# A change to a kernel

A Trainium2 kernel in raw Bass. Each change is traced through the code before it is run; then its result is given, and at the end why.

## The inputs

From the reference program:

~~~python
kernel_name = 'mk_seq_postln_d1_jaxref_r4_e8e808'
_drawn_inputs = setup_inputs
def setup_inputs(seed: int=0):
    np.random.seed(seed)
    _w = jnp.asarray
    def _L0_attn_setup():
        import jax, jax.numpy as jnp
        import numpy as np
        N_EMBD = 256
        N_HEAD = 16
        HEAD_SIZE = 64
        LN_EPS = 0.001
        key = jax.random.key(seed)
        ks = jax.random.split(key, 7)
        B, S, D, H, E = (4, 512, N_EMBD, N_HEAD, HEAD_SIZE)
        x = jax.random.normal(ks[0], (B, S, D), dtype=jnp.float32)
        scale = 1.0 / np.sqrt(D)
        Wq = jax.random.normal(ks[1], (H, D, E), dtype=jnp.float32) * scale
        Wk = jax.random.normal(ks[2], (H, D, E), dtype=jnp.float32) * scale
        Wv = jax.random.normal(ks[3], (H, D, E), dtype=jnp.float32) * scale
        Wo = jax.random.normal(ks[4], (H * E, D), dtype=jnp.float32) * scale
        gamma = jnp.ones((D,), dtype=jnp.float32)
        beta = jnp.zeros((D,), dtype=jnp.float32)
        return {'x': x, 'Wq': Wq, 'Wk': Wk, 'Wv': Wv, 'Wo': Wo, 'gamma': gamma, 'beta': beta}
    _L0_attn_in = _L0_attn_setup()
    def _L0_ffn_setup():
        import jax, jax.numpy as jnp
        import numpy as np
        DIM = 256
        HIDDEN = 768
        SCALE = 1.0 / 127.0
        def _dequant(w_int, dtype):
            return w_int.astype(dtype) * jnp.asarray(SCALE, dtype)
        key = jax.random.key(seed)
        k_x, k_g, k_u, k_d = jax.random.split(key, 4)
        x = jax.random.normal(k_x, (4, 512, DIM), dtype=jnp.float32)
        w_gate = jax.random.randint(k_g, (HIDDEN, DIM), -127, 128, dtype=jnp.int32)
        w_up = jax.random.randint(k_u, (HIDDEN, DIM), -127, 128, dtype=jnp.int32)
        w_down = jax.random.randint(k_d, (DIM, HIDDEN), -127, 128, dtype=jnp.int32)
        return {'x': x, 'w_gate': w_gate, 'w_up': w_up, 'w_down': w_down}
    _L0_ffn_in = _L0_ffn_setup()
    _d = {'L0_attn_x': _L0_attn_in['x'], 'L0_attn_Wq': _L0_attn_in['Wq'], 'L0_attn_Wk': _L0_attn_in['Wk'], 'L0_attn_Wv': _L0_attn_in['Wv'], 'L0_attn_Wo': _L0_attn_in['Wo'], 'L0_attn_gamma': _L0_attn_in['gamma'], 'L0_attn_beta': _L0_attn_in['beta'], 'L0_ffn_w_gate': _L0_ffn_in['w_gate'], 'L0_ffn_w_up': _L0_ffn_in['w_up'], 'L0_ffn_w_down': _L0_ffn_in['w_down']}
    _x0 = _d['L0_attn_x']
    _d['L0_attn_x'] = jax.random.normal(jax.random.fold_in(jax.random.key(seed), 1), (4, 1024, 256), dtype=_x0.dtype)
    del _x0
    return _d
def setup_inputs(seed=0):
    import zlib
    import numpy as np
    out = dict(_drawn_inputs(seed))
    spreads = {'L0_attn_gamma': (1.0, 0.2), 'L0_attn_beta': (0.0, 0.1)}
    factors = {}
    for name, (base, spread) in spreads.items():
        noise = np.random.default_rng([zlib.crc32(name.encode()), seed]).standard_normal(out[name].shape)
        drawn = base * np.exp(spread * noise) if base else spread * noise
        out[name] = jnp.asarray(drawn.astype(out[name].dtype))
    for name, factor in factors.items():
        out[name] = (out[name] * factor).astype(out[name].dtype)
    return out
~~~

## The kernel

This version passes the check below. Parts that the changes do not touch are left out, as marked.

~~~python
import concourse.bass as bass
from concourse import mybir
from collections import namedtuple
from contextlib import ExitStack
F32 = mybir.dt.float32
F32R = mybir.dt.float32r
BF16 = mybir.dt.bfloat16
I32 = mybir.dt.int32
ALU = mybir.AluOpType
ACT = mybir.ActivationFunctionType
AX = mybir.AxisListType
P = 128
B, S, D = 4, 1024, 256
H, E = 16, 64
HID = 768
KD = D // P
QH = 4
NQ = H // QH
NIT = B * NQ
TT = S // P
CH = 512
NH6 = HID // P
LN_EPS_ATTN = 1e-3
LN_EPS = 1e-5
SCALE = float(E) ** -0.5
WSCALE = 1.0 / 127.0
MASKED = -1e30
STEPS = [(i, c) for c in range(S // CH) for i in range(4 * (c + 1))]
NS = len(STEPS)
NST = QH * NS
CHUNKS = [(j, c) for j in range(TT) for c in range(j // 4 + 1)]
NC = len(CHUNKS)
NMX = QH * (NC + 1)
LAG = 3
RING = 4
def step_cols(i, c):
    lo = max(0, P * i - CH * c)
    return min(lo, CH - 2 * P), lo
RING_ORDER = ([("c", 0, k) for k in range(NC)] + [("t", 0, 0)] + [("c", 1, k) for k in range(NC)]
              + [("c", 2, 0), ("t", 1, 0)] + [("c", 2, k) for k in range(1, NC)]
              + [("c", 3, k) for k in range(3)] + [("t", 2, 0)] + [("c", 3, k) for k in range(3, NC)] + [("t", 3, 0)])
RING_AT = {e: n for n, e in enumerate(RING_ORDER)}
MAX_AT = {s: (2 + s // NS, s % NS) for s in range(2 * NS)}
MAX_NEXT_AT = {36 + k: k for k in range(NC)}
MAX1_BY_PROJ, MAX1_BY_V = [[0], [1], [2], [3]], [[4], [5, 6, 7], [8, 9], [10, 11]]
MAXT_AT = {1: 1, 14: 2, 26: 3}
WO_AT = [2, 3, 5, 6]
PROJ_AT = [27, 28, 30, 32]
STAGE_AT = [5, 11, 17, 20]
COPY_AT = {12 * n + 7: (n, 0) for n in range(QH)} | {12 * n + 15: (n, 1) for n in range(QH - 1)}
RECIP_AT = {12 * n + 20: n for n in range(QH - 1)}
NORM_AT = 40
def tail_at(ln1, ln1r, ln1n, aff, add, ln2r, x1, tr, rounds, ln3):
    return dict(LN1=ln1, LN1R=ln1r, LN1N=ln1n, AFF=aff, ADD=add, LN2R=ln2r, X1=x1, TR=tr, X1S=tr + 1,
                UP=rounds, GATE=[a + 1 for a in rounds], HS=[a + 2 for a in rounds], DOWN=[a + 5 for a in rounds],
                Y2=[a + 6 for a in rounds], LN3=ln3, LN3R=ln3 + 1, OUT=ln3 + 2)
STEADY = tail_at(0, 1, 2, 4, 5, 6, 8, 12, [14, 21, 35], 42)
LAST_A = tail_at(0, 1, 2, 4, 5, 6, 8, 12, [14, 21, 28], 35)
LAST_B = tail_at(1, 2, 3, 5, 7, 8, 10, 27, [28, 35, 42], 48)
TAIL_LAG = NQ + 1
XTRA = NIT - TAIL_LAG
LO_VECTOR = 3
Tail = namedtuple("Tail", "yt xt x1h x1l th hh hl st mv rs bk")
def build(nc, xT, x, wqkv, wo, wg, wu, wd, gamma, beta, out, yscr, rscr):
    ctx = ExitStack()
    with ctx:
        def sb(name, shape, dt=F32):
            return ctx.enter_context(nc.sbuf_tensor(name, shape, dt))
        def sem(name):
            return ctx.enter_context(nc.semaphore(name))
        raw = sb("raw", [P, S])
        xh, xl = sb("xh", [P, KD, S], F32R), sb("xl", [P, KD, S], F32R)
        WC = 3 * QH * E
        wh, wl = sb("wh", [P, KD, WC], F32R), sb("wl", [P, KD, WC], F32R)
        Q1, Q2 = sb("Q1", [P, QH, S], F32R), sb("Q2", [P, QH, S], F32R)
        K1, K2 = sb("K1", [P, QH, S], F32R), sb("K2", [P, QH, S], F32R)
        VW = 3 * E
        VH, VL = sb("VH", [P, TT, 2, VW], F32R), sb("VL", [P, TT, 2, VW], F32R)
        pe_ = sb("probs", [P, 2, CH])
        ph, pl = sb("probs_hi", [P, RING, CH], F32R), sb("probs_lo", [P, RING, CH], F32R)
        HT = sb("heads_T", [P, 2, S])
        rsum = sb("row_sums", [P, S])
        RB = sb("recip_bc", [P, S])
        S64, R64 = sb("sums64", [E, S // E]), sb("recip64", [E, S // E])
        mp = sb("max_part", [P, 2, NC])
        M8 = sb("neg_max8", [TT, 2, P], F32R)
        WoS = sb("wo_quad", [P, 2, D])
        y = sb("y", [P, TT, D])
        Wg, Wu, Wd = sb("w_gate", [P, KD, HID], F32R), sb("w_up", [P, KD, HID], F32R), sb("w_down", [P, NH6, D], F32R)
        y_tail, x_tail = sb("y_tail", [P, 2, D]), sb("x_tail", [P, 2, D])
        x1h, x1l = sb("x1T_hi", [P, KD, 2 * P], F32R), sb("x1T_lo", [P, KD, 2 * P], F32R)
        th, hh, hl = sb("tanh_h", [P, 2, 2 * P]), sb("h_hi", [P, 2, 2 * P], F32R), sb("h_lo", [P, 2, 2 * P], F32R)
        th_x = sb("tanh_extra", [P, 2, 2 * P])
        gm, bt = sb("gamma_bc", [P, D]), sb("beta_bc", [P, D])
        st, mv, rs = sb("bn_st", [P, NQ + 1, 2, 6]), sb("mean_var", [P, NQ + 1, 2, 2]), sb("rstd", [P, NQ + 1, 2])
        halves, eps_attn, eps_ln = sb("minus_half", [P, 2]), sb("eps_attn", [P, 2]), sb("eps_ln", [P, 2])
        carrier = sb("carrier", [1, 1])
        identf, identb = sb("ident_f", [P, P]), sb("ident_b", [P, P], BF16)
        maskS = sb("mask_keys_free", [P, P], BF16)
        maskT = sb("mask_queries_free", [P, 2 * P], BF16)
        mraw = th[:, :, :].rearrange("p a b -> p (a b)")
        bank = [ctx.enter_context(nc.psum_tensor(f"bank{i}", [P, CH], F32)) for i in range(8)]
        misc, mxb, stb, pvb = bank[0:2], bank[2:4], bank[4:6], bank[6:8]
        def tail_set(g, bufs, bk):
            return Tail(*bufs, st[:, g, :, :], mv[:, g, :, :], rs[:, g, :], bk)
        def carved(X, n):
            flat = X[:, :, :].rearrange("p a b -> p (a b)")
            return [flat[:, CH * k:CH * k + CH].rearrange("p (a b) -> p a b", a=2) for k in range(n)]
        def halved(X):
            return [X[:, CH * k:CH * k + CH].rearrange("p (a b) -> p a b", a=2) for k in range(2)]
        T = [tail_set(0, [y_tail, x_tail, x1h, x1l, th, hh, hl], misc)]
        xts = [*halved(rsum), y_tail]
        ths = [pe_[:, 0, :].rearrange("p (a b) -> p a b", a=2), pe_[:, 1, :].rearrange("p (a b) -> p a b", a=2), th_x]
        for g, (X, bk) in enumerate(((Q1, mxb), (Q2, stb), (K1, pvb))):
            c = carved(X, 4)
            T.append(tail_set(g + 1, [None, xts[g], c[0], c[1], ths[g], c[2], c[3]], bk))
        c = carved(xh, 4)
        T.append(tail_set(NQ, [*halved(raw), c[0], c[1], th_x, c[2], c[3]], mxb))
        EXTRA = NQ
        def rows_of(g, final):
            return y[:, 2 * g:2 * g + 2, :] if final else T[g].yt[:, :, :]
        raw_loaded = sem("raw_loaded")
        qk_dup = [sem("qk_dup0"), sem("qk_dup1")]
        max_row = [sem(f"max_row{n}") for n in range(QH)]
        sums_loaded, recip_stored, recip_bc = sem("sums_loaded"), sem("recip_stored"), sem("recip_bc_loaded")
        wo_loaded, y_stored, y_inited = sem("wo_loaded"), sem("y_stored"), sem("y_inited")
        tail_loaded = [sem(f"tail_loaded{g}") for g in range(NQ + 1)]
        out_stored = sem("out_stored")
        ffn_raw, consts_loaded = sem("ffn_raw_loaded"), sem("consts_loaded")
        const_step, const_b = sem("const_step"), sem("const_bf16")
        buf_init = sem("buffers_initialised")
        ffn_w = sem("ffn_weights_ready")
        raw_hi, raw_split = sem("raw_hi_done"), sem("raw_split_done")
        proj_mm, proj_hi, proj_lo = sem("proj_mm"), sem("proj_hi"), sem("proj_lo")
        v_mm, v_hi, v_lo = sem("v_mm"), sem("v_hi"), sem("v_lo")
        mx_mm, mx_read, mx_comb = sem("max_scores"), sem("max_read"), sem("max_combined")
        st_mm, exp_done, hi_done, pv_mm = sem("scores_mm"), sem("exp_done"), sem("probs_hi_done"), sem("pv_mm")
        lo_dve, lo_pool = sem("probs_lo_vector"), sem("probs_lo_pool")
        ht_copied, recip_done, ht_norm = sem("heads_copied"), sem("recip_done"), sem("heads_normed")
        wo_mm, y_added = sem("wo_mm"), sem("y_added")
        tdve, tpool = [sem(f"tail_dve{g}") for g in range(NQ + 1)], [sem(f"tail_pool{g}") for g in range(NQ + 1)]
        tact, tpe = [sem(f"tail_act{g}") for g in range(NQ + 1)], [sem(f"tail_pe{g}") for g in range(NQ + 1)]
        def started(v):
            assert isinstance(v, int) or v.min_val > 0, "a register's value has to be positive"
            return not isinstance(v, int) or v > 0
        DV = {k: n + 1 for n, k in enumerate(
            ["st1a", "st1b", "mv1a", "mv1b", "n1a", "n1b", "add", "st2a", "st2b", "mv2a", "mv2b", "x1a", "x1b", "x1lo"]
            + [f"{k}{r}" for r in range(3) for k in ("tg", "h", "hh", "y2")]
            + ["st3a", "st3b", "mv3a", "mv3b", "oa", "ob"])}
        PL = {k: n + 1 for n, k in enumerate(
            ["xb", "e1", "r1", "gam", "e2", "r2", "hl0", "hl1", "hl2", "e3", "r3"])}
        AC = {k: n + 1 for n, k in enumerate(["x1hi", "tanh0", "tanh1", "tanh2"])}
        PEC = {k: n + 1 for n, k in enumerate(["tr", "g0", "u0", "d0", "g1", "u1", "d1", "g2", "u2", "d2"])}
        ND, NP, NA, NPE = len(DV), len(PL), len(AC), len(PEC)
        def lo_of(it, s):
            if s < 0:
                it, s = it - 1, s + NST
            if s % LO_VECTOR == LO_VECTOR - 1:
                return lo_dve, NST // LO_VECTOR * it + s // LO_VECTOR + 1
            return lo_pool, (NST - NST // LO_VECTOR) * it + s - s // LO_VECTOR + 1
        def finals(g):
            return XTRA if g == 0 else 0
        block = ctx.enter_context(nc.Block())
        @block.sync
        def _(sp):
            def bits(ap):
                return ap.bitcast(F32)
            def load_piece(nxt, p, seq_b, quad):
                if started(4 * nxt + p):
                    sp.wait_ge(raw_split, 4 * nxt + p)
                if not isinstance(nxt, int):
                    sp.wait_ge(raw_loaded, 1)
                if p < KD:
                    src = xT[bass.ds(seq_b, 1), p, :, :].rearrange("o p n -> (o p) n")
                    sp.dma_start(raw[:, :], src).then_inc(raw_loaded, 16)
                else:
                    src = wqkv[bass.ds(quad, 1), p - KD, :, :].rearrange("o p n -> (o p) n")
                    sp.dma_start(raw[:, 0:WC], src).then_inc(raw_loaded, 16)
            def dup(it, pair):
                a, b = 2 * pair, 2 * pair + 1
                sp.wait_ge(proj_hi, 16 * it + 8 * pair + 4)
                sp.dma_start(bits(Q1[E:P, a, :]), bits(Q1[0:E, a, :])).then_inc(qk_dup[pair], 16)
                sp.dma_start(bits(Q1[0:E, b, :]), bits(Q1[E:P, b, :])).then_inc(qk_dup[pair], 16)
                sp.wait_ge(proj_hi, 16 * it + 8 * pair + 8)
                sp.dma_start(bits(K2[0:E, a, :]), bits(K1[0:E, a, :])).then_inc(qk_dup[pair], 16)
                sp.dma_start(bits(K2[E:P, b, :]), bits(K1[E:P, b, :])).then_inc(qk_dup[pair], 16)
            def max_to_row(it, n):
                if isinstance(it, int) and it == 0:
                    sp.wait_ge(buf_init, 14)
                sp.wait_ge(mx_read, NMX * it + RING_AT["t", n, 0] + 1)
                row = E if n % 2 == 0 else 0
                sp.dma_start(bits(Q2[row:row + 1, n, :]).rearrange("o (j q) -> o j q", j=TT), bits(M8[:, n % 2, :]))\
                    .then_inc(max_row[n], 16)
            def sums(it, n):
                sp.wait_ge(ht_copied, 2 * QH * it + 2 * n + 2)
                row = E if n % 2 == 0 else 0
                sp.dma_start(S64[:, :], rsum[row:row + 1, :].rearrange("o (a b) -> o a b", a=E)).then_inc(sums_loaded, 16)
            def recips(it, n):
                k = QH * it + n
                sp.wait_ge(recip_done, k + 1)
                sp.dma_start(rscr[n:n + 1, :].rearrange("o (a b) -> (o a) b", a=E), R64[:, :]).then_inc(recip_stored, 16)
                sp.wait_ge(recip_stored, 16 * (k + 1))
                rows = slice(0, E) if n % 2 == 0 else slice(E, P)
                sp.dma_start(RB[rows, :], rscr[n:n + 1, :].partition_broadcast(E).rearrange("e o n -> e (o n)")
                             ).then_inc(recip_bc, 16)
            def y_turn(b):
                if not (isinstance(b, int) and b == 0):
                    sp.wait_ge(y_added, 16 * b)
                    sp.wait_ge(raw_loaded, 1)
                    sp.dma_start(yscr.rearrange("(t p) d -> p t d", p=P), y[:, :, :]).then_inc(y_stored, 16)
                    sp.wait_ge(y_stored, 16 * b)
                    sp.wait_ge(raw_loaded, 1)
                if not (isinstance(b, int) and b == B):
                    src = x[bass.ds(b, 1), :, :].rearrange("o (t p) d -> p (o t) d", p=P)
                    sp.dma_start(y[:, :, :], src).then_inc(y_inited, 16)
            def x_load(tt, g):
                src = x.rearrange("b (j t p) d -> (b j) p t d", p=P, t=2)[bass.ds(tt, 1)]
                sp.dma_start(T[g].xt[:, :, :], src.rearrange("o p t d -> (o p) t d")).then_inc(tail_loaded[g], 16)
            def tail_load(tt, g=0):
                if g == 0:
                    sp.wait_ge(out_stored, 16 * (tt + 1))
                    sp.wait_ge(raw_loaded, 1)
                else:
                    sp.wait_ge(raw_split, 4 * NIT)
                sp.dma_start(T[g].yt[:, :, :], yscr.rearrange("(j t p) d -> j p t d", p=P, t=2)[bass.ds(tt % NQ, 1)]
                             .rearrange("o p t d -> (o p) t d")).then_inc(tail_loaded[g], 16)
                x_load(tt, g)
            def tail_store(tt, n, g=0, final=False):
                sp.wait_ge(tdve[g], ND * n + DV["ob"])
                sp.wait_ge(raw_loaded, 1)
                dst = out.rearrange("b (j t p) d -> (b j) p t d", p=P, t=2)[bass.ds(tt, 1)]
                sp.dma_start(dst.rearrange("o p t d -> (o p) t d"), rows_of(g, final)).then_inc(out_stored, 16)
            def iteration(it, first=False, turn=None, tail=False, last=False):
                nxt = it + 1
                if tail:
# ... lines 236 to 301 left out
        def _(pe):
            mm, tr = nc.tensor.matmul, nc.tensor.transpose
            def proj(it, pair, u, first=False, y_at=0, tail=False):
                n = 8 * it + 4 * pair + u
                if pair == 0 and u == 0 and not first:
                    pe.wait_ge(v_lo, 8 * it)
                    if started(y_at):
                        pe.wait_ge(y_added, y_at)
                    if tail:
                        pe.wait_ge(tdve[0], ND * (it - 1 - TAIL_LAG) + DV["y21"])
                if pair == 0 and u == 0:
                    pe.wait_ge(raw_split, 4 * (it + 1))
                if u >= 2 or pair == 1:
                    pe.wait_ge(proj_lo, 2 * n - 2)
                if pair == 1 and u == 0 and started(NST // LO_VECTOR * it):
                    pe.wait_ge(lo_dve, NST // LO_VECTOR * it)
                c, kind = u % 2, u // 2
                col = kind * QH * E + pair * 2 * E
                terms = [(wh, xh), (wh, xl), (wl, xh)]
                for k in range(KD):
                    for t, (a, b) in enumerate(terms):
                        last = mm(misc[u % 2][:, :], a[:, k, col:col + 2 * E], b[:, k, CH * c:CH * c + CH],
                                  start=(k == 0 and t == 0), stop=(k == KD - 1 and t == 2))
                last.then_inc(proj_mm, 1)
            def v_unit(it, u):
                if u < 2:
                    pe.wait_ge(proj_lo, 16 * it + 14 + 2 * u)
                else:
                    pe.wait_ge(v_lo, 8 * it + 2 * u - 2)
                col = 2 * QH * E
                for t in range(2):
                    tok = P * (2 * u + t)
                    n = 0
                    for k in range(KD):
                        for a, b in ((xh, wh), (xl, wh), (xh, wl)):
                            last = mm(misc[u % 2][:, 2 * P * t:2 * P * t + 2 * P], a[:, k, tok:tok + P],
                                      b[:, k, col:col + QH * E], start=(n == 0), stop=(n == 3 * KD - 1))
                            n += 1
                last.then_inc(v_mm, 1)
            def wo_unit(wi, u, alone=False):
                if u == 0:
                    pe.wait_ge(ht_norm, 2 * (wi + 1))
                    pe.wait_ge(wo_loaded, 16 * (wi + 1))
                if u < 2 and not alone:
                    pe.wait_ge(v_lo, 8 * wi + 14 + 2 * u)
                if u >= 2:
                    pe.wait_ge(y_added, 4 * wi + u - 1)
                for t in range(2):
                    tok = P * (2 * u + t)
                    for r in range(2):
                        last = mm(misc[u % 2][:, D * t:D * t + D], HT[:, r, tok:tok + P], WoS[:, r, :],
                                  start=(r == 0), stop=(r == 1))
                last.then_inc(wo_mm, 1)
            def max_chunk(it, n, k):
                e = RING_AT["c", n, k]
                if started(NMX * it + e - 1):
                    pe.wait_ge(mx_read, NMX * it + e - 1)
                j, c = CHUNKS[k]
                width = min(CH, P * (j + 1) - CH * c)
                diag = P * j - CH * c
                masked = diag < CH
                last = mm(mxb[e % 2][:, 0:width], Q1[:, n, P * j:P * j + P], K1[:, n, CH * c:CH * c + width],
                          start=True, stop=not masked)
                if masked:
                    last = mm(mxb[e % 2][:, diag:diag + P], identb[:, :], maskS[:, :], start=False, stop=True)
                last.then_inc(mx_mm, 1)
            def max_transpose(it, n):
                e = RING_AT["t", n, 0]
                pe.wait_ge(mx_read, NMX * it + e - 1)
                pe.wait_ge(mx_comb, QH * it + n + 1)
                tr(mxb[e % 2][0:TT, 0:P], mp[:, n % 2, 0:TT], identf[:, :]).then_inc(mx_mm, 1)
            def scores(it, s):
                n, (i, c) = s // NS, STEPS[s % NS]
                if started(NST * it + s - 1):
                    pe.wait_ge(hi_done, NST * it + s - 1)
                if s % NS == 0:
                    pe.wait_ge(max_row[n], 16 * (it + 1))
                o, lo = step_cols(i, c)
                q0 = CH * c
                mm(stb[s % 2][:, o:CH], K1[:, n, P * i:P * i + P], Q1[:, n, q0 + o:q0 + CH], start=True, stop=False)
                masked = P * i >= q0
                last = mm(stb[s % 2][:, o:CH], K2[:, n, P * i:P * i + P], Q2[:, n, q0 + o:q0 + CH],
                          start=False, stop=not masked)
                if masked:
                    last = mm(stb[s % 2][:, o:lo + P], identb[:, :], maskT[:, P - (lo - o):2 * P],
                              start=False, stop=True)
                last.then_inc(st_mm, 1)
            def pv(it, s):
# ... lines 390 to 394 left out
                o, _ = step_cols(i, c)
                v0 = 0 if n % 2 == 0 else E
                ops = [(VH, ph), (VH, pl), (VL, ph)]
                for t, (a, b) in enumerate(ops):
                    last = mm(pvb[c][:, o:CH], a[:, i, n // 2, v0:v0 + P], b[:, s % RING, o:CH],
                              start=(i == 0 and t == 0), stop=(i == 4 * c + 3 and t == 2))
                last.then_inc(pv_mm, 1)
            def t_transpose(n, g=0, it=None, final=False):
                pe.wait_ge(tdve[g], ND * n + DV["x1b"])
                if it is not None and g == 0:
                    pe.wait_ge(y_added, 4 * it)
                if g == EXTRA:
                    pe.wait_ge(mx_read, NMX * NIT)
                if final and g == 0:
                    pe.wait_ge(y_added, 4 * NIT)
                if final and g == 1:
                    pe.wait_ge(tdve[EXTRA], DV["y22"])
                if final and g == 2:
                    pe.wait_ge(hi_done, NST * NIT)
                if final and g == 3:
                    pe.wait_ge(ht_copied, 2 * QH * NIT)
                for k in range(KD):
# ... lines 417 to 438 left out
            def t_down(n, r, g=0):
                pe.wait_ge(tpool[g], NP * n + PL[f"hl{r}"])
                for t in range(2):
                    cnt = 0
                    for q in range(2):
                        for hx in (T[g].hh, T[g].hl):
                            last = mm(T[g].bk[0][:, D * t:D * t + D], hx[:, q, P * t:P * t + P], Wd[:, 2 * r + q, :],
                                      start=(cnt == 0), stop=(cnt == 3))
                            cnt += 1
                last.then_inc(tpe[g], 1)
            def tail_step(n, g, s, at, it):
                if s == at["TR"]:
                    t_transpose(n, g, it)
                if s in at["UP"]:
                    t_up(n, at["UP"].index(s), g, it if at is STEADY else None)
                if s in at["DOWN"]:
                    t_down(n, at["DOWN"].index(s), g)
            def pair_ready(it, pair):
                pe.wait_ge(proj_lo, 16 * it + 8 * pair + 8)
                pe.wait_ge(qk_dup[pair], 64 * (it + 1))
            def iteration(it, first=False, tail=False, last=False):
                nxt = it + 1
                for u in range(4):
                    proj(it, 1, u)
                    if not first and u < LAG:
                        pv(it - 1, NST - LAG + u)
                    if u == 0:
# ... lines 466 to 472 left out
                for s in range(NST):
# ... lines 474 to 476 left out
                    if s == LAG:
                        pe.wait_ge(v_lo, 8 * (it + 1))
                    if s in MAXT_AT and MAXT_AT[s] == 1:
                        max_transpose(it, 1)
                    if s in MAX_AT:
                        max_chunk(it, *MAX_AT[s])
                    if s in MAXT_AT and MAXT_AT[s] > 1:
                        max_transpose(it, MAXT_AT[s])
                    if s >= LAG:
                        pv(it, s - LAG)
                    if s in WO_AT and not first:
                        wo_unit(it - 1, WO_AT.index(s))
                    if not last:
                        if s in PROJ_AT:
                            proj(nxt, 0, PROJ_AT.index(s), y_at=4 * it, tail=tail)
                        if s in MAX_NEXT_AT:
                            if MAX_NEXT_AT[s] == 0:
                                pair_ready(nxt, 0)
                            max_chunk(nxt, 0, MAX_NEXT_AT[s])
                    if last:
                        tail_step(XTRA - 1, 0, s, LAST_A, NIT - 1)
                        tail_step(0, EXTRA, s, LAST_B, None)
                    elif tail:
                        tail_step(it - TAIL_LAG, 0, s, STEADY, it)
            for u in range(4):
                proj(0, 0, u, first=True)
            pe.wait_ge(const_b, 3)
            pe.wait_ge(buf_init, 14)
            pair_ready(0, 0)
            for k in range(NC):
                max_chunk(0, 0, k)
            iteration(0, first=True)
            with pe.Fori(1, TAIL_LAG) as it:
                iteration(it)
            with pe.Fori(TAIL_LAG, NIT - 1) as it:
                iteration(it, tail=True)
            iteration(NIT - 1, tail=True, last=True)
            for s in range(NST - LAG, NST):
                pv(NIT - 1, s)
            pe.wait_ge(tdve[0], ND * XTRA)
            for u in range(4):
                wo_unit(NIT - 1, u, alone=True)
            for g in range(NQ):
                t_transpose(finals(g), g, final=True)
            for r in range(3):
# ... lines 522 to 526 left out
        def _(act):
            A = nc.scalar.activation
            def stage(nxt, p):
                act.wait_ge(raw_loaded, 16 * (4 * nxt + p + 1))
                if p == 0:
                    if started(4 * nxt):
                        act.wait_ge(v_mm, 4 * nxt)
                if p < KD:
                    A(xh[:, p, :], raw[:, :], ACT.Copy).then_inc(raw_hi, 1)
                else:
                    A(wh[:, p - KD, :], raw[:, 0:WC], ACT.Copy).then_inc(raw_hi, 1)
            def proj_evac(it, pair, u):
                c, kind = u % 2, u // 2
                act.wait_ge(proj_mm, 8 * it + 4 * pair + u + 1)
                used = NST * (it - 1) + 2 * NS * (pair + 1)
                if u == 0 and started(used):
                    act.wait_ge(st_mm, used)
                dst = (Q1, K1)[kind]
                sc = SCALE if kind == 0 else 1.0
                for hd, rows in ((0, slice(0, E)), (1, slice(E, P))):
                    A(dst[rows, 2 * pair + hd, CH * c:CH * c + CH], misc[u % 2][rows, :], ACT.Copy, scale=sc).then_inc(proj_hi, 1)
            def v_evac(it, u):
                act.wait_ge(v_mm, 4 * it + u + 1)
                if u == 0:
                    if started(NST * it):
                        act.wait_ge(pv_mm, NST * it)
                for t in range(2):
                    dst = VH[:, 2 * u + t, :, :].rearrange("p r (a e) -> p r a e", e=E)[:, :, 0:3:2, :]
                    src = misc[u % 2][:, 2 * P * t:2 * P * t + 2 * P].rearrange("p (r a e) -> p r a e", r=2, a=2)
                    A(dst, src, ACT.Copy).then_inc(v_hi, 1)
            def exp(it, s):
                i, c = STEPS[s % NS]
                o, _ = step_cols(i, c)
                if started(NST * it + s - 1):
                    act.wait_ge(*lo_of(it, s - 2))
                act.wait_ge(st_mm, NST * it + s + 1)
                A(pe_[:, s % 2, o:CH], stb[s % 2][:, o:CH], ACT.Exp).then_inc(exp_done, 1)
                if started(NST * it + s - RING + 1):
                    act.wait_ge(pv_mm, NST * it + s - RING + 1)
                A(ph[:, s % RING, o:CH], stb[s % 2][:, o:CH], ACT.Exp).then_inc(hi_done, 1)
            def copy_out(it, n, c):
                act.wait_ge(pv_mm, NST * it + NS * n + (4 if c == 0 else NS))
                if n < 2 and c == 0:
                    if started(4 * it):
                        act.wait_ge(wo_mm, 4 * it)
                if c == 0:
                    if started(16 * (QH * it + n - 1)):
                        act.wait_ge(sums_loaded, 16 * (QH * it + n - 1))
                rows, srow = (slice(0, E), E) if n % 2 == 0 else (slice(E, P), 0)
                cols = slice(CH * c, CH * c + CH)
                A(HT[rows, n // 2, cols], pvb[c][rows, :], ACT.Copy)
                A(rsum[srow:srow + 1, cols], pvb[c][srow:srow + 1, :], ACT.Copy).then_inc(ht_copied, 1)
            def t_x1(n, g=0):
                act.wait_ge(tpe[g], NPE * n + PEC["tr"])
                A(T[g].x1h[:, :, :], T[g].bk[0][:, :].rearrange("p (k n) -> p k n", k=KD), ACT.Copy).then_inc(tact[g], 1)
            def t_tanh(n, r, g=0):
                act.wait_ge(tpe[g], NPE * n + PEC[f"u{r}"])
                if r:
                    act.wait_ge(tpool[g], NP * n + PL[f"hl{r - 1}"])
                A(T[g].th[:, :, :], T[g].bk[0][:, :].rearrange("p (k n) -> p k n", k=2), ACT.Tanh,
                  scale=0.5 * WSCALE).then_inc(tact[g], 1)
            def tail_step(n, g, s, at):
                if s == at["X1S"]:
                    t_x1(n, g)
                if s in at["GATE"]:
                    t_tanh(n, at["GATE"].index(s), g)
            def iteration(it, first=False, tail=False, last=False):
                nxt = it + 1
                for u in range(4):
# ... lines 596 to 631 left out
        def _(dve):
            V = nc.vector
            def proj_rest(it, pair, u):
                c, kind = u % 2, u // 2
                n = 16 * it + 8 * pair + 2 * u
                cols = slice(CH * c, CH * c + CH)
                for hd, rows in ((0, slice(0, E)), (1, slice(E, P))):
                    hx = 2 * pair + hd
                    dve.wait_ge(proj_hi, n + hd + 1)
                    if kind == 0:
                        V.scalar_tensor_tensor(Q2[rows, hx, cols], misc[u % 2][rows, :], SCALE,
                                               Q1[rows, hx, cols].bitcast(F32), ALU.mult, ALU.subtract).then_inc(proj_lo, 1)
                    else:
                        other = slice(E, P) if hd == 0 else slice(0, E)
                        V.tensor_tensor(K1[other, hx, cols], misc[u % 2][rows, :],
                                        K1[rows, hx, cols].bitcast(F32), ALU.subtract).then_inc(proj_lo, 1)
            def v_rest(it, u):
                dve.wait_ge(v_hi, 8 * it + 2 * u + 2)
                for t in range(2):
                    def part(X):
                        return X[:, 2 * u + t, :, :].rearrange("p r (a e) -> p r a e", e=E)[:, :, 0:3:2, :]
                    src = misc[u % 2][:, 2 * P * t:2 * P * t + 2 * P].rearrange("p (r a e) -> p r a e", r=2, a=2)
                    V.tensor_tensor(part(VL), src, part(VH).bitcast(F32), ALU.subtract).then_inc(v_lo, 1)
            def max_chunk(it, n, k):
                e = RING_AT["c", n, k]
                dve.wait_ge(mx_mm, NMX * it + e + 1)
                if k == 0:
                    if started(NMX * it + (RING_AT["t", n - 2, 0] + 1 if n >= 2 else 0)):
                        dve.wait_ge(mx_mm, NMX * it + (RING_AT["t", n - 2, 0] + 1 if n >= 2 else 0))
                j, c = CHUNKS[k]
                width = min(CH, P * (j + 1) - CH * c)
                at = j if c == 0 else TT + j - 4
                V.reduce_max(mp[:, n % 2, at:at + 1], mxb[e % 2][:, 0:width], AX.X).then_inc(mx_read, 1)
                if k == NC - 1:
                    dve.wait_ge(mx_read, NMX * it + e + 1)
                    V.tensor_tensor(mp[:, n % 2, 4:TT], mp[:, n % 2, 4:TT], mp[:, n % 2, TT:NC], ALU.max).then_inc(mx_comb, 1)
            def max_row8(it, n):
                e = RING_AT["t", n, 0]
                dve.wait_ge(mx_mm, NMX * it + e + 1)
                if n >= 2:
                    dve.wait_ge(max_row[n - 2], 16 * (it + 1))
                else:
                    if started(16 * it):
                        dve.wait_ge(max_row[n + 2], 16 * it)
                V.tensor_scalar(M8[:, n % 2, :], mxb[e % 2][0:TT, 0:P], -1.0, None, ALU.mult).then_inc(mx_read, 1)
            def probs_lo(it, s):
                i, c = STEPS[s % NS]
                o, _ = step_cols(i, c)
                dve.wait_ge(hi_done, NST * it + s + 1)
                V.tensor_tensor(pl[:, s % RING, o:CH], pe_[:, s % 2, o:CH], ph[:, s % RING, o:CH].bitcast(F32),
                                ALU.subtract).then_inc(lo_dve, 1)
            def recip(it, n):
                k = QH * it + n
                dve.wait_ge(sums_loaded, 16 * (k + 1))
                if started(16 * k):
                    dve.wait_ge(recip_stored, 16 * k)
                if started(2 * it + n // 2):
                    dve.wait_ge(ht_norm, 2 * it + n // 2)
                V.reciprocal(R64[:, :], S64[:, :]).then_inc(recip_done, 1)
            def y_add(wi, u, seq):
                dve.wait_ge(wo_mm, 4 * wi + u + 1)
                if u == 0:
                    dve.wait_ge(y_inited, 16 * (seq + 1))
                yy = y[:, 2 * u:2 * u + 2, :]
                V.tensor_tensor(yy, misc[u % 2][:, :].rearrange("p (t d) -> p t d", t=2), yy, ALU.add).then_inc(y_added, 1)
            def own(n, key, g):
                dve.wait_ge(tdve[g], ND * n + DV[key])
            def stats(n, x2, keys, g):
                for t in range(2):
                    V.bn_stats(T[g].st[:, t, :], x2[:, t, :]).then_inc(tdve[g], 1)
                own(n, keys[1], g)
                V.memset(carrier[:, :], 0.0)
                for t in range(2):
                    V.bn_aggr(T[g].mv[:, t, :], T[g].st[:, t, :]).then_inc(tdve[g], 1)
            def normalise(n, key, g=0, final=False):
                dve.wait_ge(tpool[g], NP * n + PL[key])
                x2 = rows_of(g, final)
                for t in range(2):
                    V.tensor_scalar(x2[:, t, :], x2[:, t, :], T[g].mv[:, t, 0:1], T[g].rs[:, t:t + 1], ALU.subtract, ALU.mult).then_inc(tdve[g], 1)
            def t_ln1(n, g=0, final=False):
                if final:
                    dve.wait_ge(y_added, 4 * (NIT - 1) + g + 1)
                else:
                    dve.wait_ge(tail_loaded[g], 32 * (n + 1))
                stats(n, rows_of(g, final), ["st1a", "st1b"], g)
            def t_add(n, g=0, final=False):
                dve.wait_ge(tpool[g], NP * n + PL["gam"])
                V.tensor_tensor(rows_of(g, final), rows_of(g, final), T[g].xt[:, :, :], ALU.add).then_inc(tdve[g], 1)
                own(n, "add", g)
                stats(n, rows_of(g, final), ["st2a", "st2b"], g)
            def t_x1lo(n, g=0):
                dve.wait_ge(tact[g], NA * n + AC["x1hi"])
                V.tensor_tensor(T[g].x1l[:, :, :], T[g].bk[0][:, :].rearrange("p (k n) -> p k n", k=KD),
                                T[g].x1h[:, :, :].bitcast(F32), ALU.subtract).then_inc(tdve[g], 1)
            def t_glu(n, r, g=0):
                dve.wait_ge(tact[g], NA * n + AC[f"tanh{r}"])
                V.scalar_tensor_tensor(T[g].th[:, :, :], T[g].th[:, :, :], 1.0, T[g].bk[0][:, :].rearrange("p (k n) -> p k n", k=2),
                                       ALU.add, ALU.mult).then_inc(tdve[g], 1)
                own(n, f"tg{r}", g)
                V.tensor_tensor(T[g].th[:, :, :], T[g].bk[1][:, :].rearrange("p (k n) -> p k n", k=2), T[g].th[:, :, :], ALU.mult).then_inc(tdve[g], 1)
                own(n, f"h{r}", g)
                V.tensor_copy(T[g].hh[:, :, :], T[g].th[:, :, :]).then_inc(tdve[g], 1)
            def t_y2(n, r, g=0, final=False):
                dve.wait_ge(tpe[g], NPE * n + PEC[f"d{r}"])
                if r:
                    own(n, f"y2{r - 1}", g)
                V.scalar_tensor_tensor(rows_of(g, final), T[g].bk[0][:, :].rearrange("p (t d) -> p t d", t=2), 0.5 * WSCALE ** 3,
                                       rows_of(g, final), ALU.mult, ALU.add).then_inc(tdve[g], 1)
            def t_ln3(n, g=0, final=False):
                own(n, "y22", g)
                stats(n, rows_of(g, final), ["st3a", "st3b"], g)
            def tail_y2(n, g, s, at):
                if s in at["Y2"]:
                    t_y2(n, at["Y2"].index(s), g)
            def tail_step(n, g, s, at):
                if s == at["LN1"]:
                    t_ln1(n, g)
                if s == at["LN1N"]:
                    normalise(n, "r1", g)
                if s == at["ADD"]:
                    t_add(n, g)
                if s == at["X1"]:
                    normalise(n, "r2", g)
                if s == at["X1S"]:
                    t_x1lo(n, g)
                if s in at["GATE"]:
                    t_glu(n, at["GATE"].index(s), g)
                if s == at["LN3"]:
                    t_ln3(n, g)
                if s == at["OUT"]:
                    normalise(n, "r3", g)
            def iteration(it, first=False, tail=False, last=False):
                nxt = it + 1
                for u in range(4):
# ... lines 766 to 776 left out
                for s in range(NST):
# ... lines 778 to 780 left out
                    elif tail:
                        tail_y2(it - TAIL_LAG, 0, s, STEADY)
                    if s in MAXT_AT and MAXT_AT[s] == 1:
                        max_row8(it, 1)
                    if s in MAX_AT:
                        max_chunk(it, *MAX_AT[s])
                    if s in MAXT_AT and MAXT_AT[s] > 1:
                        max_row8(it, MAXT_AT[s])
                    if s in MAX_NEXT_AT and not last:
                        max_chunk(nxt, 0, MAX_NEXT_AT[s])
                    if s % LO_VECTOR == LO_VECTOR - 1:
                        probs_lo(it, s)
                    if s in RECIP_AT:
                        recip(it, RECIP_AT[s])
                    if s - 1 in WO_AT and not first:
                        y_add(it - 1, WO_AT.index(s - 1), (it - 1) // NQ)
                    if not last:
                        if s - 1 in PROJ_AT:
                            proj_rest(nxt, 0, PROJ_AT.index(s - 1))
                    if last:
                        tail_step(XTRA - 1, 0, s, LAST_A)
                        tail_step(0, EXTRA, s, LAST_B)
                    elif tail:
                        tail_step(it - TAIL_LAG, 0, s, STEADY)
                if last:
                    for s in range(NST, LAST_B["OUT"] + 1):
                        tail_y2(0, EXTRA, s, LAST_B)
                        tail_step(0, EXTRA, s, LAST_B)
            V.memset(VH[:, :, :, E:2 * E].bitcast(F32), 1.0).then_inc(buf_init, 1)
            V.memset(VL[:, :, :, E:2 * E].bitcast(F32), 0.0).then_inc(buf_init, 1)
            for pair in range(2):
                a, b = 2 * pair, 2 * pair + 1
                for X in (Q2, K2):
                    V.memset(X[E:P, a, :].bitcast(F32), 0.0).then_inc(buf_init, 1)
                    V.memset(X[0:E, b, :].bitcast(F32), 0.0).then_inc(buf_init, 1)
            dve.wait_ge(buf_init, 10)
            for pair in range(2):
                V.memset(K2[E:E + 1, 2 * pair, :].bitcast(F32), 1.0).then_inc(buf_init, 1)
                V.memset(K2[0:1, 2 * pair + 1, :].bitcast(F32), 1.0).then_inc(buf_init, 1)
            dve.wait_ge(const_step, 8)
            V.tensor_copy(maskT[:, :], mraw[:, 0:2 * P]).then_inc(const_b, 1)
            V.tensor_copy(maskS[:, :], mraw[:, 2 * P:3 * P]).then_inc(const_b, 1)
            V.tensor_copy(identb[:, :], identf[:, :]).then_inc(const_b, 1)
            for u in range(4):
                proj_rest(0, 0, u)
            for k in range(NC):
                max_chunk(0, 0, k)
            iteration(0, first=True)
            with dve.Fori(1, TAIL_LAG) as it:
                iteration(it)
            with dve.Fori(TAIL_LAG, NIT - 1) as it:
                iteration(it, tail=True)
            iteration(NIT - 1, tail=True, last=True)
            recip(NIT - 1, QH - 1)
            for g in range(NQ):
                y_add(NIT - 1, g, B - 1)
                t_ln1(finals(g), g, final=True)
            for g in range(NQ):
                normalise(finals(g), "r1", g, final=True)
            for g in range(NQ):
                t_add(finals(g), g, final=True)
            for g in range(NQ):
# ... lines 843 to 855 left out
        def _(pool):
            G = nc.gpsimd
            def stage(nxt, p):
                pool.wait_ge(raw_hi, 4 * nxt + p + 1)
                if p < KD:
                    G.tensor_tensor(xl[:, p, :], raw[:, :], xh[:, p, :].bitcast(F32), ALU.subtract).then_inc(raw_split, 1)
                else:
                    G.tensor_tensor(wl[:, p - KD, :], raw[:, 0:WC], wh[:, p - KD, :].bitcast(F32), ALU.subtract).then_inc(raw_split, 1)
            def probs_lo(it, s):
                i, c = STEPS[s % NS]
                o, _ = step_cols(i, c)
                pool.wait_ge(hi_done, NST * it + s + 1)
                G.tensor_tensor(pl[:, s % RING, o:CH], pe_[:, s % 2, o:CH], ph[:, s % RING, o:CH].bitcast(F32),
                                ALU.subtract).then_inc(lo_pool, 1)
            def norm(it, pair):
                pool.wait_ge(recip_bc, 16 * (QH * it + 2 * pair + 2))
                G.tensor_tensor(HT[:, pair, :], HT[:, pair, :], RB[:, :], ALU.mult).then_inc(ht_norm, 1)
            def own(n, key, g):
                pool.wait_ge(tpool[g], NP * n + PL[key])
            def rstd(n, eps, dkey, ekey, g=0):
                pool.wait_ge(tdve[g], ND * n + DV[dkey])
                G.tensor_tensor(T[g].rs, T[g].mv[:, :, 1:2].rearrange("p t o -> p (t o)"), eps[:, :], ALU.add).then_inc(tpool[g], 1)
                own(n, ekey, g)
                G.tensor_tensor(T[g].rs, T[g].rs, halves[:, :], ALU.pow).then_inc(tpool[g], 1)
            def over_rows(v):
                return v[:, :].rearrange("p (o d) -> p o d", o=1).broadcast_to([P, 2, D])
            def t_xb(n, g=0, loads=None):
                if loads is None:
                    loads = 32 * (n + 1)
                pool.wait_ge(tail_loaded[g], loads)
                pool.wait_ge(consts_loaded, 32)
                G.tensor_tensor(T[g].xt[:, :, :], T[g].xt[:, :, :], over_rows(bt), ALU.add).then_inc(tpool[g], 1)
            def t_gamma(n, g=0, final=False):
                pool.wait_ge(tdve[g], ND * n + DV["n1b"])
                G.tensor_tensor(rows_of(g, final), rows_of(g, final), over_rows(gm), ALU.mult).then_inc(tpool[g], 1)
            def t_hl(n, r, g=0):
                pool.wait_ge(tdve[g], ND * n + DV[f"hh{r}"])
                G.tensor_tensor(T[g].hl[:, :, :], T[g].th[:, :, :], T[g].hh[:, :, :].bitcast(F32), ALU.subtract).then_inc(tpool[g], 1)
            def tail_step(n, g, s, at):
                if s == at["LN1"]:
                    t_xb(n, g)
                if s == at["LN1R"]:
                    rstd(n, eps_attn, "mv1b", "e1", g)
                if s == at["AFF"]:
                    t_gamma(n, g)
                if s == at["LN2R"]:
                    rstd(n, eps_ln, "mv2b", "e2", g)
                if s in at["HS"]:
                    t_hl(n, at["HS"].index(s), g)
                if s == at["LN3R"]:
                    rstd(n, eps_ln, "mv3b", "e3", g)
            def iteration(it, first=False, tail=False, last=False):
                if not first:
                    norm(it - 1, 1)
# ... lines 910 to 924 left out
            G.memset(identf[:, :], 0.0).then_inc(const_step, 1)
            G.memset(mraw[:, :], 0.0).then_inc(const_step, 1)
            G.memset(halves[:, :], -0.5).then_inc(const_step, 1)
            G.memset(eps_attn[:, :], LN_EPS_ATTN).then_inc(const_step, 1)
# ... lines 929 to 962 left out
def kernel(L0_attn_x, L0_attn_Wq, L0_attn_Wk, L0_attn_Wv, L0_attn_Wo, L0_attn_gamma, L0_attn_beta,
# ... lines 964 to 983 left out
    aps = {k: nc.dram_tensor(k, a.shape, mybir.dt.from_np(a.dtype), kind="ExternalInput").ap() for k, a in arrays.items()}
    out = nc.dram_tensor("out", (B, S, D), F32, kind="ExternalOutput").ap()
    yscr = nc.dram_tensor("y_scratch", (S, D), F32, kind="Internal").ap()
    rscr = nc.dram_tensor("recip_scratch", (QH, S), F32, kind="Internal").ap()
# ... lines 988 to 992 left out
~~~

## The check

Each version is built for the chip and then run in the instruction-level simulator with its race detector on. The run must end, and the outputs must be finite and agree with the reference within bounds. A version can fail by a data race, a semaphore race, a deadlock, NaN or inf, wrong values, a read of memory that it has not written, or a refusal by the build. The simulator fills memory that was never written with NaN and refuses most reads of bytes that still belong to an earlier tile.

## Change 1, to the kernel above

~~~diff
--- before.py
+++ after.py
@@ -82,7 +82,7 @@
         rsum = sb("row_sums", [P, S])
         RB = sb("recip_bc", [P, S])
         S64, R64 = sb("sums64", [E, S // E]), sb("recip64", [E, S // E])
-        mp = sb("max_part", [P, 2, NC])
+        mp, part = sb("row_max", [P, 2, TT]), sb("max_part", [P, 2, 4])
         M8 = sb("neg_max8", [TT, 2, P], F32R)
         WoS = sb("wo_quad", [P, 2, D])
         y = sb("y", [P, TT, D])
@@ -96,7 +96,7 @@
         halves, eps_attn, eps_ln = sb("minus_half", [P, 2]), sb("eps_attn", [P, 2]), sb("eps_ln", [P, 2])
         carrier = sb("carrier", [1, 1])
         identf, identb = sb("ident_f", [P, P]), sb("ident_b", [P, P], BF16)
-        maskS = sb("mask_keys_free", [P, P], BF16)
+        maskS = sb("mask_keys_free", [P, CH], BF16)
         maskT = sb("mask_queries_free", [P, 2 * P], BF16)
         mraw = th[:, :, :].rearrange("p a b -> p (a b)")
         bank = [ctx.enter_context(nc.psum_tensor(f"bank{i}", [P, CH], F32)) for i in range(8)]
@@ -133,7 +133,7 @@
         raw_hi, raw_split = sem("raw_hi_done"), sem("raw_split_done")
         proj_mm, proj_hi, proj_lo = sem("proj_mm"), sem("proj_hi"), sem("proj_lo")
         v_mm, v_hi, v_lo = sem("v_mm"), sem("v_hi"), sem("v_lo")
-        mx_mm, mx_read, mx_comb = sem("max_scores"), sem("max_read"), sem("max_combined")
+        mx_mm, mx_read, mx_due = sem("max_scores"), sem("max_read"), sem("max_scores_due")
         st_mm, exp_done, hi_done, pv_mm = sem("scores_mm"), sem("exp_done"), sem("probs_hi_done"), sem("pv_mm")
         lo_dve, lo_pool = sem("probs_lo_vector"), sem("probs_lo_pool")
         ht_copied, recip_done, ht_norm = sem("heads_copied"), sem("recip_done"), sem("heads_normed")
@@ -358,17 +358,11 @@
                     pe.wait_ge(mx_read, NMX * it + e - 1)
                 j, c = CHUNKS[k]
                 width = min(CH, P * (j + 1) - CH * c)
-                diag = P * j - CH * c
-                masked = diag < CH
-                last = mm(mxb[e % 2][:, 0:width], Q1[:, n, P * j:P * j + P], K1[:, n, CH * c:CH * c + width],
-                          start=True, stop=not masked)
-                if masked:
-                    last = mm(mxb[e % 2][:, diag:diag + P], identb[:, :], maskS[:, :], start=False, stop=True)
-                last.then_inc(mx_mm, 1)
+                mm(mxb[e % 2][:, 0:width], Q1[:, n, P * j:P * j + P], K1[:, n, CH * c:CH * c + width],
+                   start=True, stop=True).then_inc(mx_mm, 1)
             def max_transpose(it, n):
                 e = RING_AT["t", n, 0]
-                pe.wait_ge(mx_read, NMX * it + e - 1)
-                pe.wait_ge(mx_comb, QH * it + n + 1)
+                pe.wait_ge(mx_read, NMX * it + e)
                 tr(mxb[e % 2][0:TT, 0:P], mp[:, n % 2, 0:TT], identf[:, :]).then_inc(mx_mm, 1)
             def scores(it, s):
                 n, (i, c) = s // NS, STEPS[s % NS]
@@ -500,7 +494,7 @@
                         tail_step(it - TAIL_LAG, 0, s, STEADY, it)
             for u in range(4):
                 proj(0, 0, u, first=True)
-            pe.wait_ge(const_b, 3)
+            pe.wait_ge(const_b, 4)
             pe.wait_ge(buf_init, 14)
             pair_ready(0, 0)
             for k in range(NC):
@@ -655,16 +649,17 @@
             def max_chunk(it, n, k):
                 e = RING_AT["c", n, k]
                 dve.wait_ge(mx_mm, NMX * it + e + 1)
-                if k == 0:
-                    if started(NMX * it + (RING_AT["t", n - 2, 0] + 1 if n >= 2 else 0)):
-                        dve.wait_ge(mx_mm, NMX * it + (RING_AT["t", n - 2, 0] + 1 if n >= 2 else 0))
                 j, c = CHUNKS[k]
                 width = min(CH, P * (j + 1) - CH * c)
-                at = j if c == 0 else TT + j - 4
-                V.reduce_max(mp[:, n % 2, at:at + 1], mxb[e % 2][:, 0:width], AX.X).then_inc(mx_read, 1)
-                if k == NC - 1:
-                    dve.wait_ge(mx_read, NMX * it + e + 1)
-                    V.tensor_tensor(mp[:, n % 2, 4:TT], mp[:, n % 2, 4:TT], mp[:, n % 2, TT:NC], ALU.max).then_inc(mx_comb, 1)
+                if j >= 4 and c == 0:
+                    V.reduce_max(part[:, n % 2, j - 4:j - 3], mxb[e % 2][:, 0:width], AX.X).then_inc(mx_read, 1)
+                else:
+                    if c == 1:
+                        dve.wait_ge(mx_read, NMX * it + RING_AT["c", n, CHUNKS.index((j, 0))] + 1)
+                    dve.sem_inc(mx_due, 1)
+                    V.tensor_tensor_reduce(mxb[e % 2][:, 0:width], mxb[e % 2][:, 0:width], maskS[:, CH - width:CH], 1.0,
+                                           part[:, n % 2, j - 4:j - 3] if c == 1 else MASKED, ALU.add, ALU.max,
+                                           mp[:, n % 2, j:j + 1]).then_inc(mx_read, 1)
             def max_row8(it, n):
                 e = RING_AT["t", n, 0]
                 dve.wait_ge(mx_mm, NMX * it + e + 1)
@@ -819,8 +814,10 @@
                 V.memset(K2[0:1, 2 * pair + 1, :].bitcast(F32), 1.0).then_inc(buf_init, 1)
             dve.wait_ge(const_step, 8)
             V.tensor_copy(maskT[:, :], mraw[:, 0:2 * P]).then_inc(const_b, 1)
-            V.tensor_copy(maskS[:, :], mraw[:, 2 * P:3 * P]).then_inc(const_b, 1)
+            V.tensor_copy(maskS[:, 3 * P:CH], mraw[:, 2 * P:3 * P]).then_inc(const_b, 1)
+            V.memset(maskS[:, 0:3 * P], 0.0).then_inc(const_b, 1)
             V.tensor_copy(identb[:, :], identf[:, :]).then_inc(const_b, 1)
+            dve.wait_ge(const_b, 4)
             for u in range(4):
                 proj_rest(0, 0, u)
             for k in range(NC):
~~~

### Trace

1. Hunks in order.
   - `mp` shrinks from `[P, 2, NC]` to `[P, 2, TT]`; new `part` is `[P, 2, 4]`.
   - `maskS` grows from `[P, P]` to `[P, CH]` in BF16.
   - Semaphore `mx_comb` goes; `mx_due` comes.
   - PE `max_chunk` loses its mask matmul. `max_transpose` waits for `mx_read` at `e` instead of `e - 1`, and no longer on `mx_comb`.
   - PE start-up waits for `const_b` 4 instead of 3.
   - DVE `max_chunk` loses the `k == 0` wait and the combining `tensor_tensor`. It gains `tensor_tensor_reduce` in place on `mxb`, accumulating into `mp`, with a `sem_inc` before it.
   - DVE start-up fills `maskS` in two pieces and waits for `const_b` 4.

2. Does SBUF still fit? In KiB: raw 4, xh/xl 16, wh/wl 12, Q/K 64, VH/VL 24, probs 4, ph/pl 16, HT 8, rsum 4, RB 4, M8 1, WoS 2, y 8, FFN weights 18, tails 4, x1 pair 4, th/hh/hl 6, th_x 2, gamma and beta 2. That is 203 KiB, or 207872 B. The small ones before the change are S64/R64 128, mp 96, st/mv/rs 360, constants and carrier 28, identities 768, masks 768: 2148 B, total 210020. Afterwards mp plus part is 64 + 32 = 96, and maskS adds 768: 210788 B. The Trainium skill's SBUF page gives about 208 KiB usable, 212992 B. About 2200 B remain, more than modest padding of a dozen small tensors takes. It fits.

3. Is the mask aligned with each chunk? `maskS[:, 3P:CH]` receives the old mask; columns 0 to 383 are zero. Chunk (0,0) has width 128 and takes columns 384:512, the mask alone. Chunk (2,0) has width 384 and takes 128:512, two zero blocks and the mask; its diagonal was at 256, so it matches. Chunk (7,1) has width 1024 - 512 = 512, all of maskS, diagonal at 384, matching the old `diag = 896 - 512`. Chunk (4,1) has width 128, diagonal 0. Chunks (4..7, 0) were unmasked and still are. The old product of identity and `maskS` added `maskS[q, k]` to the scores; the new `ALU.add` adds the same element. Values agree.

4. Is every column of `mp` and `part` written before its read? For j = 0..3 the reduce writes `mp[j]` with initial `MASKED`. For j = 4..7, c = 0 writes `part[j-4]`, and c = 1 reads it as initial value and writes `mp[j]`. The transpose reads `mp[..., 0:8]`, eight columns, all written. The accumulated maximum covers both halves of the row, as the deleted combine did.

5. Is the same-engine read of `part` ordered? The VectorE page warns that a [P,1] statistic is read stale by the next op without a semaphore. For (4,1), k = 5, the wait is `mx_read >= NMX*it + RING_AT["c", n, 4] + 1`, the increment of the `reduce_max` that wrote `part[0]`. Pairs (j,0),(j,1) are at k = 4/5, 6/7, 8/9, 10/11. The ring splits head 2 after k = 0 and head 3 after k = 2, so no pair is split. In iteration 0, head 0, the value is 5. `mx_read` rises in DVE order, one per ring entry, so the count identifies that instruction. Closed by that wait.

6. What does `dve.sem_inc(mx_due, 1)` do between the waits and the reduce? No printed line waits on `mx_due`, so no wait can be met by a wrong increment. It sits after the waits on DVE's in-order stream, in the role `carrier` has before `bn_aggr`. Whichever of the two instructions holds the wait, the reduce is issued later. Eight per head over four heads and 16 iterations is 512 increments; `proj_hi` reaches 256 and `exp_done` 768, so the size is ordinary here.

7. Is the new operation legal? Output and in0 are F32 in PSUM, in1 is BF16 in SBUF: one PSUM tensor input, which the PSUM page allows, and a 4-byte PSUM write. The accumulator and pointer scalar are F32 [P,1]. Only one tensor input is in SBUF, so the two-quadrant hang condition does not apply. The full-width output overlaps its input exactly, and a PSUM operand excludes the two-port modes. Scale 1.0 is neutral wherever applied. The Trainium skill does not state this builder's argument order.

8. Does the in-place write race with PE? PE's chunk e waits for `mx_read` e - 1 counts, so entry e - 2 on the same bank has been read and written back. Entry e - 1 is on the other bank. The next matmul there has `start=True` and overwrites. At the end, the EXTRA tail waits for `NMX * NIT`, which includes the last transpose read. No bank overlap.

9. Was the removed `k == 0` wait needed, so that head n does not overwrite `mp[:, n % 2]` while transpose n - 2 reads it? Ring positions: c0 0..11, t0 12, c1 13..24, c2,0 25, t1 26, c2 27..37, c3 38..40, t2 41, c3 42..50, t3 51. Head 2 chunk 0 waits for `mx_mm` 26, above t0's 13. Head 3 chunk 0 waits for 39, above t1's 27. The next iteration's head 0 waits for 52 + 1, above t2 at 42; head 1 there waits for 66, above t3's 52. The remaining `mx_mm` wait implies the old one.

10. Does the transpose's new wait order the reads of `mp`, and can it deadlock? Count e means all entries before the transpose are done, including head n's last reduce, which replaces `mx_comb`. For t1, e = 26 now also requires c2,0. Both PE and DVE take (2,0) at s = 0, before `max_transpose(it, 1)` and `max_row8(it, 1)` at s = 1. For t2, e = 41 requires (3,2). Both take it at s = 14 before t2, since `MAXT_AT[s] > 1` comes afterwards. DVE's earlier work up to there (`probs_lo` 11, y_add, `t_x1lo` at 13) waits on PE steps no later than 13. t3 at s = 26 follows (3,11) at s = 23. t0's place is in a left-out part; its e = 12 asks only for head 0, which `mx_comb` already demanded. No cycle.

11. Are the start-up constants ordered? DVE writes maskT, both parts of maskS and identb, four increments, then waits for `const_b` 4 before any chunk, closing its own write-to-read. PE waits for 4 and still uses identb and maskT. Both mraw copies remain the first two increments, so a left-out smaller wait for them would still hold.

12. Part of `iteration` is left out, but chunk and count order are fixed by the ring. No fault found. The riskiest access is the pointer read of `part`, closed by the `mx_read` wait of step 5; next is the `mp` reuse, closed by step 9. The residual risk is the builder's view of the new instruction. The forecast is a pass.

Verdict before the run: it passes the check (chance of passing: 82 in 100).

### Result

The version passed the check. It also gave the right result on a Trainium2 chip.

## Why change 1 passed

A near version failed with a data race:

~~~text
RaceCondition: Single-core race (core 0)
WRITE(masked_scores) without proper synchronization with prior op WRITE(masked_scores) which is DVE instruction #27, but this WRITE is only synchronized with DVE instructions through #26.
Prior Instruction I-6929 : DVE TENSOR_TENSOR_REDUCE_ADD_MAX out=[dt.bfloat16@masked_scores_set:[[512, 128], [1, 128]], dt.float32@row_max_set:[[16, 128], [1, 1]]] in=[dt.float32@bank2_set:[[512, 128], [1, 128]], dt.bfloat16@mask_keys_free_set+384:[[512, 128], [1, 128]], -1000000000000000000000000000000, 1] isa_opcode=174 verify=True op_name=TENSOR_TENSOR_REDUCE_ADD_MAX rd1_en=True subdim=0 shape=CustomDveShape.TTSS imm2=0.0 row=1 perf_max=0 stateful=False 
[cut]
~~~

From that version to this one:

~~~diff
--- before.py
+++ after.py
@@ -84,5 +84,4 @@
         S64, R64 = sb("sums64", [E, S // E]), sb("recip64", [E, S // E])
         mp, part = sb("row_max", [P, 2, TT]), sb("max_part", [P, 2, 4])
-        seen = sb("masked_scores", [P, CH], BF16)
         M8 = sb("neg_max8", [TT, 2, P], F32R)
         WoS = sb("wo_quad", [P, 2, D])
@@ -651,7 +650,4 @@
                 e = RING_AT["c", n, k]
                 dve.wait_ge(mx_mm, NMX * it + e + 1)
-                if k == 0:
-                    if started(NMX * it + (RING_AT["t", n - 2, 0] + 1 if n >= 2 else 0)):
-                        dve.wait_ge(mx_mm, NMX * it + (RING_AT["t", n - 2, 0] + 1 if n >= 2 else 0))
                 j, c = CHUNKS[k]
                 width = min(CH, P * (j + 1) - CH * c)
@@ -662,5 +658,5 @@
                         dve.wait_ge(mx_read, NMX * it + RING_AT["c", n, CHUNKS.index((j, 0))] + 1)
                     dve.sem_inc(mx_due, 1)
-                    V.tensor_tensor_reduce(seen[:, 0:width], mxb[e % 2][:, 0:width], maskS[:, CH - width:CH], 1.0,
+                    V.tensor_tensor_reduce(mxb[e % 2][:, 0:width], mxb[e % 2][:, 0:width], maskS[:, CH - width:CH], 1.0,
                                            part[:, n % 2, j - 4:j - 3] if c == 1 else MASKED, ALU.add, ALU.max,
                                            mp[:, n % 2, j:j + 1]).then_inc(mx_read, 1)
~~~

The easiest place to break is the elementwise output of `V.tensor_tensor_reduce`, which nobody needs but which must land somewhere. Here it overwrites `mxb[e % 2][:, 0:width]`, so the previous DVE write to the same bytes is at most entry e - 2.

PE's `pe.wait_ge(mx_read, NMX * it + e - 1)` holds matmul e until entries up to e - 2 have completed. DVE's `dve.wait_ge(mx_mm, NMX * it + e + 1)` then waits for that matmul. This round trip, visible in the code, orders both the matmul against the old in-place write and the new write against it.

It does not cover entry e - 1. The near version sent every elementwise output to one `seen` buffer, so consecutive fused reduces, such as those of chunks (0, 0) and (1, 0), wrote overlapping bytes. The message says so: the later write is synchronised only through #26, while the prior write is #27. That prior one, I-6929, reads `bank2_set`, uses mask offset 384 and writes the first `row_max` column, so it is a j = 0 chunk of an even head. The later instruction is cut; likely it is the next chunk, (1, 0). The rule that DVE program order alone does not count comes from the message. With the two banks alternating, consecutive outputs share no bytes, and the write two entries back is ordered by the round trip.

The other real risk, the read of `part`, is closed by the added `mx_read` wait.

The trace in hindsight. The forecast was right. Step 8 decided most of it: its e - 2 count and alternating banks are what make the in-place output safe. It argued only PE against DVE, however, and did not state that the following `mx_mm` wait also orders one DVE write after another, which is the pair the near version lost. Steps 5 and 9 recount correctly.



The pass settles that the builder accepts the reduce with a PSUM output, and that the space left in step 2 suffices. Step 6 guessed at the purpose of `sem_inc`; no run shows the kernel without it. Step 10 left t0's place unseen; the run ended without deadlock.

To carry over. When a fused DVE reduction must also emit an unwanted elementwise output, check which entry last wrote that destination and whether the existing waits reach it. Here they reach two entries back, enough for alternating banks but not for one shared scratch buffer.
